# A change to a kernel

A Trainium2 kernel in Tile. Each change is traced through the code before it is run; then its result is given, and at the end why.

## The inputs

From the reference program:

~~~python
kernel_name = 'mk_gnn_ffn_d2_gnn_r32_03c08d'
~~~

The reference program's inputs, by name, type and shape:

~~~text
x: float32 [3125, 256]
src: int32 [50000]
dst: int32 [50000]
L0_gnn_weight: float32 [256, 256]
L0_gnn_bias: float32 [256]
L0_ffn_gamma: float32 [256]
L0_ffn_beta: float32 [256]
L0_ffn_Wr: float32 [256, 8]
L0_ffn_br: float32 [8]
L0_ffn_W1: float32 [8, 256, 512]
L0_ffn_b1: float32 [8, 512]
L0_ffn_W2: float32 [8, 512, 256]
L0_ffn_b2: float32 [8, 256]
L1_gnn_W1: float32 [256, 256]
L1_gnn_b1: float32 [256]
L1_gnn_W2: float32 [256, 256]
L1_gnn_b2: float32 [256]
L1_gnn_W3: float32 [256, 256]
L1_gnn_b3: float32 [256]
L1_ffn_router_w: float32 [32, 256]
L1_ffn_router_b: float32 [32]
L1_ffn_W1: float32 [32, 256, 64]
L1_ffn_b1: float32 [32, 64]
L1_ffn_W2: float32 [32, 64, 256]
L1_ffn_b2: float32 [32, 256]
~~~

## The kernel

This version passes the check below. Parts that the changes do not touch are left out, as marked.

~~~python
import heapq
import math
from contextlib import ExitStack
from types import SimpleNamespace
import concourse.bass as bass
import concourse.tile as tile
from concourse import mybir
from concourse._compat import with_exitstack
F32 = mybir.dt.float32
F32R = mybir.dt.float32r
F16 = mybir.dt.float16
BF16 = mybir.dt.bfloat16
I32 = mybir.dt.int32
U32 = mybir.dt.uint32
AF = mybir.ActivationFunctionType
OP = mybir.AluOpType
AX = mybir.AxisListType
PSUM = bass.MemoryType.PSUM
DRAM = bass.MemoryType.DRAM
N = 3125
D = 256
E = 50000
NB = 25
NP = 3128
WD = 20
EPS = 1e-5
CH = [256] * 12 + [56]
CW = 256
ND = (8, 7, 7, 7)
NDA = max(ND)
DEV = 5
def ends(e):
    u = min(max(e / E, 0), 1)
    return N * u * u, 2 * N * u * math.sqrt(u * (1 - u) / E)
def at_column(c):
    u = math.sqrt(c / N)
    return E * u, math.sqrt(E * u * (1 - u))
def sparse_tiles():
    m, d = at_column(256 * min(ND))
    n = math.ceil((E - m + DEV * d + 160) / 128)
    t = []
    for i in range(n):
        (c0, d0), (c1, d1) = (ends(E - 128 * (n - k)) for k in (i, i + 1))
        lo = math.floor(c0 - DEV * d0) - 1
        t.append((lo, min(math.ceil(c1 + DEV * d1) + 2, NP) - lo))
    for i in range(0, n, TB):
        w = max(x[1] for x in t[i:i + TB])
        t[i:i + TB] = [(min(lo, NP - w), w) for lo, _ in t[i:i + TB]]
    return t
TB = 4
NGB = 12
SP = sparse_tiles()
NS = len(SP)
ES = E - 128 * NS
NO = next(t for t in range(NS) if SP[t][0] >= 256 * NDA)
EA = ES + 128 * NO
def edge_groups():
    def width(e, k):
        s = N * ((min(e + k, E) / E) ** 2 - (e / E) ** 2)
        return math.ceil(s + 4 * s / math.sqrt(k)) + 1
# ... lines 61 to 71 left out
GR = edge_groups()
NG = len(GR)
GE = 20
GS = next(g for g in range(NG) if GR[g][1] == 1)
KA = 2
ORDER = []
# ... lines 78 to 83 left out
POS = {t: i for i, (g, t) in enumerate(ORDER)}
GORD = [g for g, t in ORDER if t == GR[g][0] + GR[g][1] - 1]
NA = len(ORDER)
ET = NA + NS - NO
ETP = -(-ET // GE) * GE
ETX = ETP + NO
FC = 256 * NDA + 112
ZC = FC + WD
BC = ZC + 2 * D
CS = BC + TB * 59
E0, H0, PG0, P0 = 8, 512, 256, 32
E1, H1, PG1, P1 = 32, 64, 128, 56
L0, L1 = 28, 40
RW = 260
SPARE = 3200
XR = SPARE + 256
W1C = 2 * H0 + 4
W2C = 4 * D
ZK = 2048.0
@with_exitstack
def gnn_moe_kernel(ctx: ExitStack, tc: tile.TileContext, io, dbg=None):
    nc = tc.nc
    dbg = dbg or {}
    V, S, G, T = nc.vector, nc.scalar, nc.gpsimd, nc.tensor
    ctx.enter_context(tc.manual_schedule())
    big = ctx.enter_context(tc.tile_pool(name="big", bufs=1))
    cst = ctx.enter_context(tc.tile_pool(name="cst", bufs=1))
    dr = ctx.enter_context(tc.tile_pool(name="dr", bufs=1, space=DRAM))
    AP_ = big.tile([128, NB, WD + NP], F16, name="A")
    A = AP_[:, :, WD:]
    X1 = dr.tile([XR, D], F32, name="X1")
    ZS = [dr.tile([NB, 128, 2 * D], F16, name=f"ZS{i}") for i in range(2)]
    R0 = dr.tile([P0 * PG0, RW], F32, name="R0")
    SPR = dr.tile([128, RW], F32, name="SPR")
    R1 = dr.tile([P1 * PG1, RW], F32, name="R1")
    W1S = dr.tile([E0, 128, W1C], F32, name="W1S")
    W2S = dr.tile([E0, 128, W2C], F32, name="W2S")
    def zslot(k):
        return A[:, k, ZC:ZC + 2 * D].rearrange("p (t d) -> p t d", t=2)
    def xslot(k):
        return xl_ if k == NB - 1 else zslot(k + 1).rearrange("p a b -> p (a b)").bitcast(F32)
    def rows_of(j):
        return 128 if j < NB - 1 else NP - 128 * (NB - 1)
    def valid_of(j):
        return 128 if j < NB - 1 else N - 128 * (NB - 1)
    few = cst.tile([128, 16], F32, name="few")
    mdeg, ih, iy, sh, half, pf, one32, mh_ = (few[:, i:i + 1] for i in range(8))
    wg = few[:, 8:10]
    ioh = cst.tile([128, 128], F16, name="ioh")
    with tc.tile_pool(name="tmp", bufs=1) as tmp:
        it = tmp.tile([128, 128], I32, name="it")
        G.iota(it, pattern=[[1, 128]], base=0, channel_multiplier=0)
        V.tensor_copy(ioh, it)
        pi = tmp.tile([128, 1], I32, name="pi")
        G.iota(pi, pattern=[[0, 1]], base=0, channel_multiplier=1)
        V.tensor_copy(pf, pi)
    ident = cst.tile([128, 128], F32, name="ident")
    V.tensor_scalar(ident, ioh[:, :128], pf, None, op0=OP.is_equal)
    ident16 = cst.tile([128, 128], F16, name="ident16")
    V.tensor_copy(ident16, ident)
    tri = cst.tile([128, 128], F16, name="tri")
    V.tensor_scalar(tri, ioh[:, :128], pf, None, op0=OP.is_gt)
    badi = cst.tile([1, 4], I32, name="badi")
    xl_ = cst.tile([128, D], F32, name="xlast")
    mv0 = cst.tile([128, NB, 2], F32, name="mv0")
    c16 = cst.tile([128, 2], F16, name="c16")
# ... lines 150 to 153 left out
    spacer = cst.tile([1, 1], F32, name="spacer")
    V.memset(mh_, -0.5)
    mhalf = mh_.to_broadcast([128, NB])
    ids = cst.tile([128, NB], I32, name="ids")
    G.iota(ids, pattern=[[128, NB]], base=0, channel_multiplier=1)
    gam = cst.tile([128, 4], F32, name="gam")
    wr = cst.tile([128, 2, E0], F32, name="wr")
    rw = cst.tile([128, 2, E1], F32, name="rw")
    brb = cst.tile([128, E0], F32, name="brb")
    rbb = cst.tile([128, E1], F32, name="rbb")
    deg = cst.tile([128, NB], F32, name="deg")
    post = cst.tile([128, NB], F32, name="post")
    dinv = cst.tile([128, NB], F32, name="dinv")
    G.memset(half, 0.5)
    st0 = {}
    sc = cst.tile([128, 48], F32, name="sc")
    sci = cst.tile([128, 8], I32, name="sci")
    nsc = [0]
    def scalar_col():
        nsc[0] += 1
        return sc[:, nsc[0] - 1:nsc[0]]
    def pow2(bound):
        s, si = scalar_col(), scalar_col()
        t = sci[:, 0:4]
        V.tensor_scalar(t[:, 0:1], bound.bitcast(I32), 23, None, op0=OP.logical_shift_right)
        V.tensor_scalar(t[:, 1:2], t[:, 0:1], 20.0, -1.0, op0=OP.max, op1=OP.mult)
        V.tensor_scalar(t[:, 2:3], t[:, 1:2], 268.0, None, op0=OP.add)
        V.tensor_scalar(s.bitcast(I32), t[:, 2:3], 23, None, op0=OP.logical_shift_left)
        V.tensor_scalar(t[:, 3:4], t[:, 2:3], -1.0, 254.0, op0=OP.mult, op1=OP.add)
        V.tensor_scalar(si.bitcast(I32), t[:, 3:4], 23, None, op0=OP.logical_shift_left)
        return s, si
    def all_max(col, ps, name="psm"):
        p = ps.tile([128, 512], F32, name=name)[:, :128]
        T.transpose(p, col.to_broadcast([128, 128]), ident)
        r = scalar_col()
        V.tensor_reduce(r, p, axis=AX.X, op=OP.max)
        return r
    def abs_max(r, ap):
        V.tensor_reduce(r, ap, axis=AX.X, op=OP.max, apply_absolute_value=True)
    steps, cur, seq = [0.0], [0.0], [0]
    todo = []
    def later(n, f, *a):
        seq[0] += 1
        heapq.heappush(todo, (cur[0] + n, seq[0], f, a))
    def advance(g):
        for dt in g:
            later(dt, advance, g)
            return
    def spawn(n, f, *a):
        later(n, lambda: advance(f(*a)))
    def tick(n=1.0):
        steps[0] += n
        while todo and todo[0][0] <= steps[0]:
            t, _, f, a = heapq.heappop(todo)
            cur[0] = t
            f(*a)
        cur[0] = steps[0]
    def drain():
        while todo:
            tick(max(todo[0][0] - steps[0], 0.01))
    LA = 7
    with tc.tile_pool(name="ab", bufs=1) as ab, \
         tc.tile_pool(name="aw", bufs=LA + 3) as aw, \
         tc.tile_pool(name="ah", bufs=10) as ahp, \
         tc.tile_pool(name="wp", bufs=2) as wp, \
         tc.tile_pool(name="aps", bufs=2, space=PSUM) as aps, \
         tc.tile_pool(name="aps1", bufs=1, space=PSUM) as aps1:
        key = ab.tile([128, ETX], F32, name="key")
        sT = key.bitcast(I32)
        nc.sync.dma_start(sT, io["srcT"])
        t2 = ab.tile([128, ETX], F32, name="t2")
        nc.scalar.dma_start(t2.bitcast(I32), io["dstT"])
        eo = ab.tile([128, ETX], F32, name="eo")
        nc.sync.dma_start(eo.bitcast(I32), io["eo"].to_broadcast([128, ETX]))
        ep = ab.tile([128, ETX], F32, name="ep")
        nc.scalar.dma_start(ep.bitcast(I32), io["ep"].to_broadcast([128, ETX]))
        wdt = ab.tile([128, ETX], F16, name="wdt")
        nc.sync.dma_start(wdt, io["wdt"].to_broadcast([128, ETX]))
        t = wp.tile([128, 512], F32, name="w")
# ... lines 233 to 239 left out
        iok = ab.tile([128, NB * WD], F16, name="iok")
        iot = ab.tile([128, 128, TB], F16, name="iot")
        V.tensor_copy(iot, ioh[:, :, None].to_broadcast([128, 128, TB]))
        it = wp.tile([128, 512], F32, name="w").bitcast(I32)[:, :NB * WD]
        G.iota(it, pattern=[[1, NB * WD]], base=0, channel_multiplier=0)
        V.tensor_copy(iok, it)
        zer = ab.tile([128, WD], F16, name="zer")
        V.memset(zer, 0.0)
        t1 = ab.tile([128, ETX], F32, name="t1")
        slo = ab.tile([128, ETX], F16, name="slo")
        khi = ab.tile([128, 2, ETX], F16, name="khi")
        kp, shi = khi[:, 0], khi[:, 1]
        dst = ab.tile([128, ETX], F32, name="dst")
        sti = ab.tile([1, ETX], I32, name="sti")
# ... lines 254 to 280 left out
        def bad():
            m = ab.tile([128, 8], F32, name="bad")
# ... lines 283 to 306 left out
        ini = ab.tile([128, RW], F32, name="ini")
        G.memset(ini, 0.0)
        G.iota(ini[:, RW - 1:RW].bitcast(I32), pattern=[[0, 1]], base=SPARE, channel_multiplier=1)
        ini1 = ab.tile([128, RW], F32, name="ini1")
# ... lines 311 to 316 left out
        def spare(i):
            q = P0 // 4
            G.dma_start(R0.rearrange("(g s p) c -> s p g c", p=128, s=2)[i % 2, :, i // 2 * q:(i // 2 + 1) * q],
                        (ini, ini1)[i % 2][:, None, :RW].to_broadcast([128, q, RW]))
        for i in range(8):
            later(2 + 5 * i, spare, i)
        def stats(k):
            b = ab.tile([128, 6], F32, name="bnx")
            V.bn_stats(b, xslot(k))
            V.bn_aggr(mv0[:, k], b)
        OH, BH, DH, RH = {}, {}, {}, {}
        RB = 4
        def regs(eng, i, n):
            return nc.values_load_multi_w_load_instructions(
                sti[0:1, i:i + n], engines=(eng.engine,), min_val=0, max_val=FC + WD - min(g[4] for g in GR),
                skip_runtime_bounds_check_because="columns are held below FC")[1]
        def window(v, g):
            return AP_[:, :, bass.ds(v, GR[g][4])]
        def hots(b):
            lo, n = b * TB, min(TB, ET - b * TB)
            o = ahp.tile([128, 128, TB], F16, name="o")
            V.tensor_tensor(o[:, :, :n], iot[:, :, :n], slo[:, None, lo:lo + n].to_broadcast([128, 128, n]), op=OP.is_equal)
            d = ahp.tile([128, 2, NB, TB], F16, name="d")
            q = 0 if lo < NA else 1
            V.tensor_tensor(d[:, q:, :, :n], iot[:, None, :NB, :n].to_broadcast([128, 2 - q, NB, n]),
                            khi[:, q:, None, lo:lo + n].to_broadcast([128, 2 - q, NB, n]), op=OP.is_equal)
            for i in range(n):
                t = ORDER[lo + i][1] if lo + i < NA else lo + i
                OH[t], BH[t], DH[t] = o[:, :, i], d[:, 0, :, i], d[:, 1, :, i]
        def hot(g, t):
            n = NB * GR[g][4]
            r = aw.tile([128, NB * WD], F16, name="r")
            V.tensor_scalar(r[:, :n], iok[:, :n], key[:, POS[t]:POS[t] + 1], None, op0=OP.is_equal)
            RH[t] = r[:, :n]
        pieces = [(i, e, k) for e in range(E0) for k in range(2) for i in range(2)]
        pb1 = aps1.tile([128, 2, E0 * 4], F32, name="pb1")
        nrm = ab.tile([128, 2, 2 * E0], F32, name="nrm")
        def piece(i, e, k):
            x = wp.tile([128, 512], F32, name="w")
            nc.sync.dma_start(x, io["w1" if i == 0 else "w2"][e, :, k * 512:(k + 1) * 512])
            yield 12
            j = ab.tile([128, 512], BF16, name="junk")
            S.activation(j, x, AF.Square, accum_out=nrm[:, i, 2 * e + k:2 * e + k + 1])
            if i == 0:
                for c in range(4):
                    T.matmul(pb1[:, k, e * 4 + c:e * 4 + c + 1], x[:, c * 128:(c + 1) * 128], gam[:, 2 + k:3 + k],
                             start=True, stop=True)
                    yield 0.5
            elif e == E0 - 1 and k == 1:
                yield 2
                yield from bound(0)
                yield from bound(1)
        for n, q in enumerate(pieces):
            spawn(40 + 8.2 * n, piece, *q)
        b1t = ab.tile([128, E0 * 4], F32, name="b1t")
        nc.scalar.dma_start(b1t.rearrange("p (e c) -> p e c", e=E0), io["b1"].rearrange("e p c -> p e c"))
        loc = ab.tile([128, 8], F32, name="loc")
        wbd = [scalar_col(), scalar_col()]
        wsc = []
        def bound(i):
            p = aps.tile([128, 512], F32, name="pl")[:, :2 * E0]
            T.matmul(p, one32.to_broadcast([128, 128]), nrm[:, i], start=True, stop=True)
            yield 2
            V.tensor_reduce(wbd[i], p, axis=AX.X, op=OP.max)
            V.tensor_scalar(wbd[i], wbd[i], 2.0, None, op0=OP.mult)
            yield 1
            G.tensor_tensor(wbd[i], wbd[i], half, op=OP.pow)
            if i == 0:
                abs_max(loc[:, 2:3], gam[:, 0:2])
                V.tensor_add(b1t, b1t, pb1[:, 0])
                V.tensor_add(b1t, b1t, pb1[:, 1])
                abs_max(loc[:, 3:4], b1t)
                nc.sync.dma_start(W1S[:, :, 2 * H0:].rearrange("e p c -> p e c"), b1t.rearrange("p (e c) -> p e c", e=E0))
                yield 4
                gmax = all_max(loc[:, 2:3], aps, "pl")
                bmax = all_max(loc[:, 3:4], aps, "pl")
                yield 4
                V.tensor_mul(wbd[0], wbd[0], gmax)
                wsc.append(pow2(wbd[0]))
                V.tensor_scalar(loc[:, 4:5], wbd[0], 16.0, bmax, op0=OP.mult, op1=OP.add)
                s, si = pow2(loc[:, 4:5])
                st0["si"] = si
                V.tensor_copy(sh, s)
                V.tensor_scalar(ih, wsc[0][1], 1.0 / ZK, None, op0=OP.mult)
                V.tensor_scalar(wg, gam[:, 0:2], wsc[0][0], None, op0=OP.mult)
                pr = aps.tile([128, 512], F32, name="pl")[:, :E0]
                for k in range(2):
                    T.matmul(pr, gam[:, 2 + k:3 + k].to_broadcast([128, 128]), wr[:, k], start=k == 0, stop=k == 1)
                yield 4
                V.tensor_add(brb, brb, pr)
                for k in range(2):
                    V.tensor_scalar(wr[:, k], wr[:, k], gam[:, k:k + 1], 1.0 / ZK, op0=OP.mult, op1=OP.mult)
            else:
                yield 4
                wsc.append(pow2(wbd[1]))
                V.tensor_mul(iy, st0["si"], wsc[1][1])
        pdeg = aps1.tile([128, NB], F32, name="pdeg")
# ... lines 414 to 418 left out
        for idx in range(-LA, len(ORDER)):
# ... lines 420 to 430 left out
            if t == t0:
                pcur[g] = aps.tile([128, 512], F32, name="ph" if g >= GS else "pl", bufs=3 if g >= GS else 2)[:, :NB * w]
# ... lines 433 to 437 left out
            if edge:
                u0, m = GR[g + 1][:2]
                for u in range(u0, u0 + m):
                    T.matmul(p.rearrange("p (a b) -> p a b", b=w)[:, :, w - 1], OH[u], BH[u], start=False,
                             stop=last and u == u0 + m - 1)
            if last:
                p = p.rearrange("p (a b) -> p a b", b=w)
# ... lines 445 to 447 left out
                else:
                    if fl % RB == 0:
                        va = regs(S, fl, min(RB, NG - KA - fl))
                    S.activation(window(va[fl % RB], g), p, AF.Copy)
                fl += 1
            if idx == 50:
                spawn(0, bad)
            tick()
        for k in range(NB):
            (nc.sync if k % 2 == 0 else nc.scalar).dma_start(xslot(k), io["x"][k * 128:(k + 1) * 128])
# ... lines 458 to 463 left out
        for k in range(NB):
            stats(k)
        drain()
        V.tensor_scalar(deg, pdeg, 1.0, None, op0=OP.max)
        kb = A[:, NB - 2, CS:CS + NS]
        V.tensor_sub(kb[:, NO:], dst[:, NA:ET], ep[:, NA:ET])
# ... lines 470 to 473 left out
        with tc.If(again > 0):
            AP2 = AP_.rearrange("p a b -> p (a b)")
            V.memset(AP2, 0.0)
            dR = wp.tile([128, 4, 128], I32, name="w")
            nc.sync.dma_start(dR, io["dstR"])
            dF = wp.tile([128, 4, 128], F32, name="w")
            V.tensor_copy(dF, dR)
            amin = ab.tile([128, 4], F32, name="amin")
            V.tensor_reduce(amin, dF, axis=AX.X, op=OP.min)
            pa = aps.tile([128, 512], F32, name="ph", bufs=3)
            for j in range(4):
                T.transpose(pa[:, j * 128:(j + 1) * 128], amin[:, j:j + 1].to_broadcast([128, 128]), ident)
            dst, ep, eo, t1, t2, shi, sti, key = (t[:, :ETP] for t in (dst, ep, eo, t1, t2, shi, sti, key))
            V.tensor_copy(ep, pa[:, :ETP])
            V.tensor_sub(dst, dst, ep)
            mrel = ab.tile([128, 1], F32, name="mrel")
            V.tensor_reduce(mrel, dst, axis=AX.X, op=OP.max)
            mra = all_max(mrel, aps, "pl")
            npi = ab.tile([1, 4], I32, name="npi")
            V.tensor_scalar(npi[:, 0:1], mra[0:1], 1.0 / WD, 0.5 / WD + 0.501, op0=OP.mult, op1=OP.add)
            pc = ab.tile([128, 1], F32, name="pc")
            V.memset(pc, 0.0)
            npr = nc.values_load(npi[0:1, 0:1], min_val=1, max_val=NP // WD + 2)
            with tc.For_i(0, npr, 1):
# ... lines 498 to 508 left out
                with tc.For_i(0, ETP, GE) as i:
                    for u in range(GE):
                        r = aw.tile([128, NB * WD], F16, name="r")
                        V.tensor_scalar(r, iok, key[:, bass.ds(i + u, 1)], None, op0=OP.is_equal)
                        o = aw.tile([128, 128], F16, name="o1", bufs=2)
                        V.tensor_tensor(o, ioh, slo[:, bass.ds(i + u, 1)].to_broadcast([128, 128]), op=OP.is_equal)
                        p = aps.tile([128, 512], F32, name="ph", bufs=3)[:, :NB * WD]
                        T.matmul(p, o, r, start=True, stop=True)
                        s = aw.tile([128, NB * WD], F16, name="r")
# ... lines 518 to 524 left out
    SZ = 1024.0
    Y = 0.4
    def split_w(pool, xl, i, w):
        wh = pool.tile([128, 2, D], F32R, name="gwh")
        wl = pool.tile([128, 2, D], F32R, name="gwlo")
        f = xl.tile([128, 2, D], F32, name="x")
        nc.sync.dma_start(f, io["gw"][i])
        b = pool.tile([128, D], F32, name="gbb")
        nc.sync.dma_start(b, io["gbias"][i].to_broadcast([128, D]))
        yield 8
        S.activation(wh, f, AF.Copy)
        yield 2
        V.tensor_sub(wl, f, wh.bitcast(F32))
        w.extend((wh, wl, b))
    pclk = [0.0]
    def pool_busy(n):
        pclk[0] = max(pclk[0], cur[0]) + n
        return pclk[0] - cur[0]
    def open_pools(st, dense):
        P = SimpleNamespace(dense=dense)
        for name, bufs, space in (("zp", NB if dense else 0, None), ("gb", 0 if dense else NGB, None),
                                  ("xl", 3 if dense else 4, None), ("gw", 1, None), ("ev", 1 if dense else 3, None),
                                  ("wk", 2, None), ("rwp", 2 if dense else 3, None), ("pg", 2, PSUM), ("sp", 2, PSUM), ("pw", 2, PSUM),
                                  ("px", 1, PSUM)):
            if bufs:
                setattr(P, name, st.enter_context(tc.tile_pool(name=name, bufs=bufs, **({"space": space} if space else {}))))
        P.evs = 1 if dense else 3
        return P
    def ztile(P, k):
        return P.zp.tile([128, 2, D], F16, name="z") if P.dense else zslot(k)
    def make_z(P, table, deg, zs):
        t = P.rwp.tile([128, 2, RW], F32, name="row")[:, 0]
        mv = t[:, :2 * NB].rearrange("p (k c) -> p k c", c=2)
        rs, nb = (t[:, i * NB:(i + 1) * NB] for i in (2, 3))
        B, fs = 4, {}
        z = [ztile(P, k) for k in range(NB)]
        xs = [t.rearrange("p a b -> p (a b)").bitcast(F32) for t in z]
        for k in range(NB):
            nc.sync.dma_start(xs[k], table[k * 128:(k + 1) * 128])
        def first(k):
            b = P.gw.tile([128, 6], F32, name="bnz", bufs=2)
            V.bn_stats(b, xs[k])
            V.bn_aggr(mv[:, k], b)
        def second(lo):
            hi = min(lo + B, NB)
            a = lambda t: t[:, lo:hi]
            G.tensor_scalar(a(rs), mv[:, lo:hi, 1], EPS, None, op0=OP.add)
            G.tensor_tensor(a(rs), a(rs), a(deg), op=OP.mult)
            G.tensor_tensor(a(rs), a(rs), a(mhalf), op=OP.pow)
            G.tensor_scalar(a(nb), a(rs), -SZ, None, op0=OP.mult)
            G.tensor_scalar(a(rs), a(rs), SZ, None, op0=OP.mult)
            G.tensor_tensor(a(nb), mv[:, lo:hi, 0], a(nb), op=OP.mult)
        def third(k):
            if k % 2 == 0:
                fs[0] = P.xl.tile([128, 2, D], F32, name="x")
            f = fs[0][:, k % 2]
            S.activation(f, xs[k], AF.Identity, scale=rs[:, k:k + 1], bias=nb[:, k:k + 1])
            S.activation(z[k][:, 0], f, AF.Copy)
            V.tensor_sub(z[k][:, 1], f, z[k][:, 0])
            if not P.dense:
                nc.sync.dma_start(zs[k], z[k].rearrange("p t d -> p (t d)"))
        for k in range(NB + B + 3):
# ... lines 587 to 590 left out
            if k >= B + 3:
                third(k - B - 3)
        return z
    SPB = []
    for t in range(NS):
        lo, wd = SP[t]
        SPB.append(A[:, t // TB, BC + t % TB * wd:BC + (t % TB + 1) * wd])
    def aggregate(P, z, w, epi, nd, gap, table=None, eye=False, zs=None, go=None, on_step=None, both=2):
        evac, pend, turn = set(), [0], [cur[0]]
        st = SimpleNamespace(g=0, n=0, rdy=[], buf={})
        st.opened = opened = set()
        tiles = [t for t in range(NS) if sum(SP[t]) > 256 * nd] if nd < len(CH) else []
        rows = zs.rearrange("k p c -> (k p) c") if zs is not None else None
        sps = {}
        def segments(t):
            lo, wd = SP[t]
            for c in range(nd, len(CH)):
                a, b = max(lo, CW * c), min(lo + wd, CW * c + CH[c])
                if a < b:
                    yield c, a, b
        touch = {c: [t for t in tiles if any(x[0] == c for x in segments(t))] for c in range(nd, len(CH))}
        def collect(c, ps):
# ... lines 613 to 618 left out
            ah = P.ev.tile([128, 2, CW], F32R, name="ah")[:, :, :cw]
            al = P.ev.tile([128, 2, CW], F32R, name="al")[:, :, :cw]
# ... lines 621 to 629 left out
            if table is not None:
                x = P.xl.tile([128, 2, D], F32, name="x")
                nc.sync.dma_start(x[:n, :len(js)], table[js[0] * 128:js[0] * 128 + n * len(js)].rearrange("(i p) d -> p i d", p=n))
            p = P.pw.tile([128, 2, D], F32, name="pw")
# ... lines 634 to 640 left out
        def gather():
            while st.g < min(len(tiles), st.n + NGB) and pclk[0] <= steps[0] + 3 and go(0):
                t = tiles[st.g]
                b = st.buf[t] = P.gb.tile([128, 2, D], F16, name="g")
                G.memset(spacer, 0.0)
                G.indirect_dma_start(out=b.rearrange("p t d -> p (t d)"), out_offset=None, in_=rows,
                                     in_offset=bass.IndirectOffsetOnAxis(ap=sidx[:, t:t + 1], axis=0))
                st.rdy.append(steps[0] + pool_busy(2.5) + 6)
                st.g += 1
        def begin(c):
            while c - 2 >= nd and c - 2 not in evac:
                tick(0.5)
            sps[c] = P.sp.tile([128, 2, CW], F32, name="sp")
# ... lines 654 to 685 left out
        for c, k in turns:
# ... lines 687 to 689 left out
            if k == 0:
                while c >= 2 and c - 2 not in evac:
                    tick(0.5)
                ps[c] = P.pg.tile([128, 2, CW], F32, name="pg")
# ... lines 694 to 709 left out
    rt = ctx.enter_context(tc.tile_pool(name="rt", bufs=1))
    pexs = [(rt.tile([128, (P0, P1)[i]], F32, name=f"pex{i}"), rt.tile([1, 64], I32, name=f"pei{i}")) for i in range(2)]
    def either(f):
        n, most = nsc[0], 0
        for dense in (False, True):
            most, nsc[0] = max(most, nsc[0]), n
            with tc.If(nc.values_load(badi[0:1, 0:1], min_val=0, max_val=1) > 0 if dense else
                       nc.values_load(badi[0:1, 0:1], min_val=0, max_val=1) < 1):
                steps[0] = cur[0] = pclk[0] = 0.0
                with ExitStack() as st:
                    f(open_pools(st, dense))
        nsc[0] = max(most, nsc[0])
    class Router:
        def __init__(self, pool, ne, page, npages, picks, bias, pex, pei):
            self.ne, self.page, self.npages, self.picks, self.bias = ne, page, npages, picks, bias
            f = lambda name, n=ne, t=F32: pool.tile([128, n], t, name=f"{name}{ne}")
# ... lines 726 to 730 left out
            self.nid = pool.tile([128, len(CH), ne], F16, name=f"nid{ne}")
            self.new = pool.tile([128, len(CH), ne], F16, name=f"new{ne}")
# ... lines 733 to 736 left out
        def top(self, wk, ps, nb, n, st):
            ne, pk = self.ne, self.picks
            l = wk.tile([128, 2, ne], F32, name="l", bufs=1)[:n, :nb]
# ... lines 740 to 742 left out
            m8 = wk.tile([128, 2, 8], F32, name="m8", bufs=1)
            i8 = wk.tile([128, 2, 8], U32, name="i8", bufs=1)
# ... lines 745 to 750 left out
            fi = wk.tile([128, pk, 2], F32, name="fi", bufs=1)
            V.tensor_copy(fi[:n, :, :nb], i8[:n, :nb, :pk].rearrange("p i k -> p k i"))
            yield Y
            h = wk.tile([128, pk, 2, ne], F16, name="hot")
# ... lines 755 to 759 left out
        def place(self, wk, ps, hot, nb, n, st):
# ... lines 761 to 763 left out
            if pk == 2:
                mask = wk.tile([128, 2, ne], F16, name="mask", bufs=1)
# ... lines 766 to 782 left out
            t = lambda name, *sh, ty=F32: wk.tile([128, *sh], ty, name=name, bufs=1)
# ... lines 784 to 833 left out
            si = wk.tile([128, pk, 2], I32, name="si")
            V.tensor_copy(si[:n, :, :nb], sf[:n, :, :nb])
            st["si"] = si
        def table(self, wk, xl, ps):
            m = len(CH) * self.ne
            nid, new = (t.rearrange("p s e -> p (s e)") for t in (self.nid, self.new))
            a = xl.tile([128, 2, D], F32, name="x")[:, 0].bitcast(F16)[:, :m]
            b = xl.tile([128, 2, D], F32, name="x")[:, 0].bitcast(F16)[:, :m]
# ... lines 842 to 845 left out
            pe = wk.tile([128, 1], F32, name="pe", bufs=1)
# ... lines 847 to 853 left out
    def scatter(table, where, rows, before):
        G.memset(spacer, 0.0)
        ins = G.indirect_dma_start(out=table, out_offset=bass.IndirectOffsetOnAxis(ap=where, axis=0),
                                   in_=rows, in_offset=None)
        for o in before:
            tc.declare_no_dep(ins.ins, o.ins, reason="distinct rows")
        before.append(ins)
        pool_busy(2.6)
    def transposed(px, get, nb, n):
        pt = px.tile([128, 2, 256], F32, name="pt")
        for i in range(nb):
            for h in range(2):
                T.transpose(pt[:, h, i * 128:i * 128 + n], get(i)[:, h * 128:(h + 1) * 128], ident[:n, :n])
        steps[0] += 0.95 * nb
        return pt
    def logits(ps, xt, w, ne, nb, n):
        for i in range(nb):
            for h in range(2):
                T.matmul(ps[:n, i * ne:(i + 1) * ne], xt[:, h, i * 128:i * 128 + n], w[:, h], start=h == 0, stop=h == 1)
        steps[0] += nb
    def row_stats(wk, u, nb, n, m):
        b = wk.tile([128, 2, 6], F32, name="bn6", bufs=1)
        for i in range(nb):
            V.bn_stats(b[:n, i], u[:n, i])
            yield 0.8
        for i in range(nb):
            V.bn_aggr(m[:n, i], b[:n, i])
        yield Y
    def z_of_x(P, zs, also):
        t = P.rwp.tile([128, 2, RW], F32, name="row")[:, 0]
        rs, nb = t[:, :NB], t[:, NB:2 * NB]
        V.tensor_scalar(rs, mv0[:, :, 1], 1.0 / SZ ** 2, EPS / SZ ** 2, op0=OP.mult, op1=OP.add)
        V.tensor_mul(rs, rs, deg)
        z, fs = [], {}
        for k in range(NB):
            for lo, hi in ((0, 3), (3, 9), (9, NB)):
                if k == lo:
                    G.tensor_tensor(rs[:, lo:hi], rs[:, lo:hi], mhalf[:, lo:hi], op=OP.pow)
                    G.tensor_tensor(nb[:, lo:hi], mv0[:, lo:hi, 0], rs[:, lo:hi], op=OP.mult)
                    G.tensor_scalar(nb[:, lo:hi], nb[:, lo:hi], -1.0, None, op0=OP.mult)
            z.append(zslot(k))
            if k % 2 == 0:
                fs[0] = P.xl.tile([128, 2, D], F32, name="x")
            f = fs[0][:, k % 2]
            S.activation(f, xslot(k), AF.Identity, scale=rs[:, k:k + 1], bias=nb[:, k:k + 1])
            S.activation(z[k][:, 0], f, AF.Copy)
            V.tensor_sub(z[k][:, 1], f, z[k][:, 0])
            nc.sync.dma_start(zs[k], z[k].rearrange("p t d -> p (t d)"))
            also(k)
        return z
    def first_conv(P):
        gw, xl, wk, rwp, px = P.gw, P.xl, P.wk, P.rwp, P.px
        nd = len(CH) if P.dense else ND[0]
        pind = px.tile([128, 512], F32, name="psm")
        V.memset(pind[:, :NB], 0.0)
        def one_hots(b):
            if b * TB < NS:
                n, wd = min(TB, NS - b * TB), SP[b * TB][1]
                V.tensor_tensor(A[:, b, BC:BC + n * wd].rearrange("p (t c) -> p t c", t=n),
                                ioh[:, None, :wd].to_broadcast([128, n, wd]),
                                kb[:, b * TB:b * TB + n, None].to_broadcast([128, n, wd]), op=OP.is_equal)
        z = make_z(P, io["x"], deg, None) if P.dense else z_of_x(P, ZS[0], one_hots)
        r0 = Router(gw, E0, PG0, P0, 2, brb, *pexs[0])
        w = []
        for j in range(min(2 * nd, NB)):
# ... lines 919 to 923 left out
        def others():
            c0 = CW * nd
            for lo in range(c0, NP, 512):
                hi = min(lo + 512, NP)
                ts = [t for t in range(NS) if SP[t][0] < hi and sum(SP[t]) > lo]
                pr = P.sp.tile([128, 2, CW], F32, name="sp").rearrange("p a b -> p (a b)")
# ... lines 930 to 934 left out
                row = xl.tile([128, 2, D], F32, name="x").rearrange("p a b -> p (a b)")
# ... lines 936 to 965 left out
        def halves(n):
            i, e, c = n // 4 % 2, n // 8, n % 4
            f = xl.tile([128, D], F32, name="f", bufs=1 if P.dense else 2)
            nc.sync.dma_start(f, io["w1" if i == 0 else "w2"][e, :, c * D:(c + 1) * D])
            yield 5
            b = xl.tile([128, 2, D], F16, name="wb", bufs=1 if P.dense else 2)
# ... lines 972 to 981 left out
        def epi0(js, p, x):
            nb, n, nv, j0 = len(js), rows_of(js[0]), valid_of(js[0]), js[0]
            u = xl.tile([128, 2, D], F32, name="x")
# ... lines 985 to 990 left out
            m = wk.tile([128, 2, 2], F32, name="m", bufs=1)
            yield from row_stats(wk, u, nb, n, m)
            nc.sync.dma_start(X1[j0 * 128:j0 * 128 + nb * n].rearrange("(i p) d -> p i d", p=n), u[:n, :nb])
            r = wk.tile([128, 3, 2], F32, name="r", bufs=1)
# ... lines 995 to 1002 left out
            zf = xl.tile([128, 2, D], F32, name="x")
# ... lines 1004 to 1006 left out
            row = rwp.tile([128, 2, RW], F32, name="row")
# ... lines 1008 to 1014 left out
            xt = xl.tile([128, 2, 256], F32, name="x")
# ... lines 1016 to 1018 left out
            ps = px.tile([128, 2, 256], F32, name="pt").rearrange("p a b -> p (a b)")
# ... lines 1020 to 1024 left out
            d = wk.tile([128, 2, 2], F32, name="d", bufs=1)
# ... lines 1026 to 1035 left out
            ps = px.tile([128, 512], F32, name="psm")
# ... lines 1037 to 1046 left out
        r0.table(wk, xl, px.tile([128, 512], F32, name="psm"))
    either(first_conv)
    with tc.tile_pool(name="ww", bufs=2) as ww, tc.tile_pool(name="mr", bufs=2) as mr, \
         tc.tile_pool(name="mx", bufs=2) as mx, tc.tile_pool(name="mh", bufs=2) as mh, \
         tc.tile_pool(name="pt", bufs=1, space=PSUM) as ptp, tc.tile_pool(name="ph", bufs=4, space=PSUM) as php, \
         tc.tile_pool(name="py", bufs=2, space=PSUM) as pyp:
        WA, WB, WT, RWS, XT, HT = {}, {}, {}, {}, {}, {}
        dep = []
        def expert(table, p, n, most):
            return nc.values_load_multi_w_load_instructions(
                table[0:1, p:p + n], engines=(nc.sync.engine,), min_val=0, max_val=most,
                skip_runtime_bounds_check_because="an expert's number is a position in a row of all the experts")[1]
        def rows0(p):
            RWS[p] = mr.tile([128, 2, RW], F32, name="rw_", bufs=3)
            nc.sync.dma_start(RWS[p], R0[p * PG0:(p + 1) * PG0].rearrange("(s p) c -> p s c", p=128))
        def first0(p):
            WA[p] = ww.tile([128, W1C], F32, name="w1")
            e, = expert(pexs[0][1], p, 1, E0 - 1)
            nc.sync.dma_start(WA[p], W1S[bass.ds(e, 1)].rearrange("a p c -> p (a c)"))
        def second0(p):
            w2 = ww.tile([128, W2C], F32, name="w2")
            e, = expert(pexs[0][1], p, 1, E0 - 1)
            nc.sync.dma_start(w2, W2S[bass.ds(e, 1)].rearrange("a p c -> p (a c)"))
            b2 = mr.tile([128, D], F32, name="b2")
            nc.sync.dma_start(b2, io["b2"][bass.ds(e, 1)].to_broadcast([128, D]))
            WB[p] = w2, b2
        def turn0(p):
            rw_ = RWS.pop(p)
            z = rw_[:, :, :D].bitcast(F16).rearrange("p s (t d) -> p s t d", t=2)
            pt = ptp.tile([128, 2, 2, 256], F16, name="pt")
# ... lines 1077 to 1080 left out
            x = mx.tile([128, 2, 2, 256], F16, name="xh", bufs=3)
# ... lines 1082 to 1084 left out
            wt = mr.tile([128, 4, 2], F32, name="wt", bufs=6)
# ... lines 1086 to 1092 left out
        def up0(p):
# ... lines 1094 to 1096 left out
            hh = mh.tile([128, 2, 4, 256], F16, name="hh")
            for c in range(4):
                ph = php.tile([128, 512], F32, name="ph")[:, :256]
                for i, (k, a, b) in enumerate([(k, a, b) for k in range(2) for a, b in ((0, 0), (0, 1), (1, 0))]):
                    T.matmul(ph, wv[:, a, k, c * 128:(c + 1) * 128], x[:, b, k], start=i == 0, stop=i == 5)
                g = mh.tile([128, 256], F32, name="g")
# ... lines 1103 to 1106 left out
        def down0(p):
# ... lines 1108 to 1110 left out
            py = pyp.tile([128, 2, D], F32, name="py")
# ... lines 1112 to 1114 left out
            o = mx.tile([128, 2, D], F32, name="o")
# ... lines 1116 to 1148 left out
    def other_convs(P):
        gw, xl, wk, rwp, px = P.gw, P.xl, P.wk, P.rwp, P.px
# ... lines 1151 to 1162 left out
        def ones_norm(i):
            ps = px.tile([128, 512], F32, name="psm")
            w = xl.tile([128, 2, D], F32, name="x")
            nc.sync.dma_start(w, io["gw"][i])
            yield 8
            wa = xl.tile([128, 2, D], F32, name="x").rearrange("p a b -> p (a b)").bitcast(F16)[:, :2 * D]
# ... lines 1169 to 1176 left out
        def layer(i, z):
# ... lines 1178 to 1181 left out
            if not last:
                zmax = gw.tile([128, NB], F32, name=f"zmax{i}")
                V.memset(zmax, 0.0)
            def before():
# ... lines 1186 to 1190 left out
                ds_ = st_["ds"] = gw.tile([128, NB], F32, name="ds")
# ... lines 1192 to 1201 left out
                if not last:
# ... lines 1203 to 1208 left out
                    st_["dn"] = gw.tile([128, NB], F32, name="dn")
# ... lines 1210 to 1216 left out
            def on_step(c, k, opened):
                begun[0] = opened
                if c == nd - 1:
                    passed.add(k)
            def free(k):
                if P.dense:
                    return len(passed) == NB
                return k in passed and (k // 2 < nd or k // 2 in begun[0])
            def epi(js, p, x):
                nb, n, j0 = len(js), rows_of(js[0]), js[0]
                u = xl.tile([128, 2, D], F32, name="x")
# ... lines 1228 to 1237 left out
                else:
                    out = xl.tile([128, 2, D], F32, name="x").bitcast(F16).rearrange("p i (t d) -> p i t d", t=2)
# ... lines 1240 to 1270 left out
            def epi_last(js, u, x):
                nb, n, nv, j0 = len(js), rows_of(js[0]), valid_of(js[0]), js[0]
                row = rwp.tile([128, 2, RW], F32, name="row")
                V.scalar_tensor_tensor(row[:n, :nb, :D], u[:n, :nb], 0.0, x[:n, :nb], op0=OP.max, op1=OP.add)
                yield 1.5
                m = wk.tile([128, 2, 2], F32, name="m", bufs=1)
                yield from row_stats(wk, row[:, :, :D], nb, n, m)
                r = wk.tile([128, 2], F32, name="r")
# ... lines 1279 to 1287 left out
                xn = xl.tile([128, 2, D], F32, name="x")
# ... lines 1289 to 1295 left out
                xt = xl.tile([128, 2, 256], F32, name="x")
# ... lines 1297 to 1299 left out
                ps = px.tile([128, 2, 256], F32, name="pt").rearrange("p a b -> p (a b)")
# ... lines 1301 to 1304 left out
                ps = px.tile([128, 512], F32, name="psm")
# ... lines 1306 to 1317 left out
        def spare(i):
            q = P1 // 7
            nc.sync.dma_start(R1.rearrange("(g p) c -> p g c", p=128)[:, i * q:(i + 1) * q],
                              SPR[:, None, :].to_broadcast([128, q, RW]))
# ... lines 1322 to 1327 left out
        r1.table(wk, xl, px.tile([128, 512], F32, name="psm"))
# ... lines 1329 to 1332 left out
    with tc.tile_pool(name="ww", bufs=8) as ww, tc.tile_pool(name="mr", bufs=6) as mr, \
         tc.tile_pool(name="mx", bufs=3) as mx, tc.tile_pool(name="mo", bufs=4) as mo, \
         tc.tile_pool(name="pt", bufs=2, space=PSUM) as ptp, tc.tile_pool(name="ph", bufs=2, space=PSUM) as php, \
         tc.tile_pool(name="py", bufs=2, space=PSUM) as pyp:
        W, RWS, XN, XT, HT = {}, {}, {}, {}, {}
        outs = []
        hts = []
        for i in range(3):
            h = mx.tile([128, 128], F32, name=f"ht{i}", bufs=1)
            V.memset(h[H1:H1 + 1], 1.0)
            hts.append(h)
        EB = 4
        def load1(p):
            if p % 2 == 0:
                t = mr.tile([128, 2, RW], F32, name="rw_")
# ... lines 1348 to 1352 left out
            w1 = ww.tile([128, 2, H1], F32, name="w1")
            nc.sync.dma_start(w1, io["m1"][bass.ds(e, 1)].rearrange("a p (k h) -> p (a k) h", k=2))
            w2 = ww.tile([H1 + 1, D + 1], F32, name="w2")
            nc.sync.dma_start(w2, io["m2"][bass.ds(e, 1)].rearrange("a p c -> p (a c)"))
            W[p] = (w1, w2)
        def norm1(p):
            XN[p] = mx.tile([128, D], F32, name="xn")
            S.activation(XN[p], RWS[p][:, :D], AF.Identity, scale=RWS[p][:, D:D + 1], bias=RWS[p][:, D + 1:D + 2])
        def turn1(p):
            pt = ptp.tile([128, 2, 128], F32, name="pt")
            x = XN.pop(p)
            for h in range(2):
                T.transpose(pt[:, h], x[:, h * 128:(h + 1) * 128], ident)
            x = mx.tile([128, 2, 128], F32, name="xt")
            S.activation(x, pt, AF.Copy)
            XT[p] = x
        def up1(p):
            ph = php.tile([128, 128], F32, name="ph")
            x = XT.pop(p)
            for k in range(2):
                T.matmul(ph[:H1], W[p][0][:, k], x[:, k], start=k == 0, stop=k == 1)
            h = hts[p % 3]
            S.activation(h[:H1], ph[:H1], AF.Relu, bias=W[p][1][:H1, D:D + 1])
            HT[p] = h
        def down1(p):
            py = pyp.tile([128, D], F32, name="py")
            T.matmul(py, HT[p][:H1 + 1], W[p][1][:, :D], start=True, stop=True)
            o = mo.tile([128, D], F32, name="o")
            V.scalar_tensor_tensor(o, py, 0.0, RWS[p][:, :D], op0=OP.max, op1=OP.add)
            G.memset(spacer, 0.0)
            ins = G.indirect_dma_start(
                out=io["out"], out_offset=bass.IndirectOffsetOnAxis(ap=RWS[p][:, D + 3:D + 4].bitcast(I32), axis=0),
                in_=o, in_offset=None, bounds_check=N - 1, oob_is_err=False)
            for q in outs:
                tc.declare_no_dep(ins.ins, q.ins, reason="distinct rows")
            outs.append(ins)
        AHEAD = 5
        def pages1(lo, hi):
            for i in range(lo - AHEAD - 2, hi + 1):
                if lo <= i + AHEAD + 2 < hi:
                    load1(i + AHEAD + 2)
                if lo <= i + 2 < hi:
                    norm1(i + 2)
                if lo <= i + 1 < hi:
                    turn1(i + 1)
                if lo <= i < hi:
                    up1(i)
                if lo <= i - 1 < hi:
                    down1(i - 1)
# ... lines 1402 to 1406 left out
_OUT = (N, D)
# ... lines 1408 to 1414 left out
    own, before = np.full(ETX, E - 1), np.full(ETX, E - 1)
# ... lines 1416 to 1460 left out
def declare(nc, arrays):
    io = {k: nc.dram_tensor(f"in_{k}", v.shape, mybir.dt.from_np(v.dtype), kind="ExternalInput").ap()
          for k, v in arrays.items()}
    io["out"] = nc.dram_tensor("out_0", _OUT, F32, kind="ExternalOutput").ap()
    return io
def kernel(**inputs):
    import concourse.bacc as _bacc
    from concourse.bass_utils import run_bass_kernel_spmd as _run
    arrays = lay_out(inputs)
    nc = _bacc.Bacc("TRN2", target_bir_lowering=False, num_devices=1)
    io = declare(nc, arrays)
    with tile.TileContext(nc) as tc:
        gnn_moe_kernel(tc, io)
    r = _run(nc, [{f"in_{k}": v for k, v in arrays.items()}], core_ids=[0])
    return r.results[0]["out_0"]
~~~

## The check

Each version is built for the chip and then run in the instruction-level simulator with its race detector on. The run must end, and the outputs must be finite and agree with the reference within bounds. A version can fail by a data race, a semaphore race, a deadlock, NaN or inf, wrong values, a read of memory that it has not written, or a refusal by the build. The simulator fills memory that was never written with NaN and refuses most reads of bytes that still belong to an earlier tile. Tile gives a tile its slot at its first write; tiles of one tag take their slots in the order in which the code first writes them, while other ready work may be reordered; a deadlock over slots is found when the kernel is built.

## Change 1, to the kernel above

~~~diff
--- before.py
+++ after.py
@@ -11,6 +11,7 @@
 F16 = mybir.dt.float16
 BF16 = mybir.dt.bfloat16
 I32 = mybir.dt.int32
+I16 = mybir.dt.int16
 U32 = mybir.dt.uint32
 AF = mybir.ActivationFunctionType
 OP = mybir.AluOpType
@@ -320,10 +321,22 @@
                         (ini, ini1)[i % 2][:, None, :RW].to_broadcast([128, q, RW]))
         for i in range(8):
             later(2 + 5 * i, spare, i)
-        def stats(k):
-            b = ab.tile([128, 6], F32, name="bnx")
-            V.bn_stats(b, xslot(k))
-            V.bn_aggr(mv0[:, k], b)
+        xs = ab.tile([128, 3, NB], F32, name="xs")
+        def load_x(k):
+            to = xl_ if k == NB - 1 else zslot(k + 1).rearrange("p a b -> p (a b)")
+            nc.sync.dma_start(to.bitcast(I16), io["x"][k * 128:(k + 1) * 128].bitcast(I16))
+        def junk():
+            return ab.tile([128, D], BF16, name="junk")
+        def sum_x(k):
+            S.activation(junk(), xslot(k), AF.Copy, accum_out=xs[:, 0, k:k + 1])
+            if k == NB - 1:
+                S.activation(xs[:, 1], xs[:, 0], AF.Copy, scale=-1.0 / D)
+        def square_x(k):
+            S.activation(junk(), xslot(k), AF.Square, bias=xs[:, 1, k:k + 1], accum_out=xs[:, 2, k:k + 1])
+        for k in range(NB):
+            later(10 + 2 * k, load_x, k)
+            later(70 + 4 * k, sum_x, k)
+            later(180 + 4 * k, square_x, k)
         OH, BH, DH, RH = {}, {}, {}, {}
         RB = 4
         def regs(eng, i, n):
@@ -348,24 +361,24 @@
             r = aw.tile([128, NB * WD], F16, name="r")
             V.tensor_scalar(r[:, :n], iok[:, :n], key[:, POS[t]:POS[t] + 1], None, op0=OP.is_equal)
             RH[t] = r[:, :n]
-        pieces = [(i, e, k) for e in range(E0) for k in range(2) for i in range(2)]
+        pieces = [(i, e, k) for i in range(2) for e in range(E0) for k in range(2)]
         pb1 = aps1.tile([128, 2, E0 * 4], F32, name="pb1")
-        nrm = ab.tile([128, 2, 2 * E0], F32, name="nrm")
+        gram = aps1.tile([128, 2, 128], F32, name="gram")
         def piece(i, e, k):
             x = wp.tile([128, 512], F32, name="w")
             nc.sync.dma_start(x, io["w1" if i == 0 else "w2"][e, :, k * 512:(k + 1) * 512])
             yield 12
-            j = ab.tile([128, 512], BF16, name="junk")
-            S.activation(j, x, AF.Square, accum_out=nrm[:, i, 2 * e + k:2 * e + k + 1])
-            if i == 0:
-                for c in range(4):
+            v = x.bitcast(BF16).rearrange("p (c t) -> p c t", t=2)[:, :, 1]
+            for c in range(4):
+                u = v[:, c * 128:(c + 1) * 128]
+                T.matmul(gram[:, i], u, u, start=e + k + c == 0, stop=e == E0 - 1 and k == 1 and c == 3)
+                if i == 0:
                     T.matmul(pb1[:, k, e * 4 + c:e * 4 + c + 1], x[:, c * 128:(c + 1) * 128], gam[:, 2 + k:3 + k],
                              start=True, stop=True)
-                    yield 0.5
-            elif e == E0 - 1 and k == 1:
+                yield 0.5
+            if e == E0 - 1 and k == 1:
                 yield 2
-                yield from bound(0)
-                yield from bound(1)
+                yield from bound(i)
         for n, q in enumerate(pieces):
             spawn(40 + 8.2 * n, piece, *q)
         b1t = ab.tile([128, E0 * 4], F32, name="b1t")
@@ -374,11 +387,15 @@
         wbd = [scalar_col(), scalar_col()]
         wsc = []
         def bound(i):
-            p = aps.tile([128, 512], F32, name="pl")[:, :2 * E0]
-            T.matmul(p, one32.to_broadcast([128, 128]), nrm[:, i], start=True, stop=True)
+            m = ab.tile([128, 128], F32, name="diag")
+            V.tensor_tensor(m, gram[:, i], ident, op=OP.mult)
+            V.tensor_reduce(loc[:, 5:6], m, axis=AX.X, op=OP.max)
+            yield 3
+            p = aps.tile([128, 512], F32, name="pl")[:, :128]
+            T.transpose(p, loc[:, 5:6].to_broadcast([128, 128]), ident)
             yield 2
             V.tensor_reduce(wbd[i], p, axis=AX.X, op=OP.max)
-            V.tensor_scalar(wbd[i], wbd[i], 2.0, None, op0=OP.mult)
+            V.tensor_scalar(wbd[i], wbd[i], 1.1, None, op0=OP.mult)
             yield 1
             G.tensor_tensor(wbd[i], wbd[i], half, op=OP.pow)
             if i == 0:
@@ -453,18 +470,16 @@
             if idx == 50:
                 spawn(0, bad)
             tick()
-        for k in range(NB):
-            (nc.sync if k % 2 == 0 else nc.scalar).dma_start(xslot(k), io["x"][k * 128:(k + 1) * 128])
         for idx in range(NA, ET):
             while made * TB < min(idx + LA + 4, ET):
                 hots(made)
                 made += 1
             T.matmul(pdeg, OH[idx], DH[idx], start=False, stop=idx == ET - 1)
             tick(0.5)
-        for k in range(NB):
-            stats(k)
         drain()
         V.tensor_scalar(deg, pdeg, 1.0, None, op0=OP.max)
+        V.tensor_copy(mv0[:, :, 0], xs[:, 0])
+        V.tensor_copy(mv0[:, :, 1], xs[:, 2])
         kb = A[:, NB - 2, CS:CS + NS]
         V.tensor_sub(kb[:, NO:], dst[:, NA:ET], ep[:, NA:ET])
         V.tensor_sub(kb[:, :NO], dst[:, ETP:], ep[:, ETP:])
@@ -556,7 +571,7 @@
         t = P.rwp.tile([128, 2, RW], F32, name="row")[:, 0]
         mv = t[:, :2 * NB].rearrange("p (k c) -> p k c", c=2)
         rs, nb = (t[:, i * NB:(i + 1) * NB] for i in (2, 3))
-        B, fs = 4, {}
+        B = 4
         z = [ztile(P, k) for k in range(NB)]
         xs = [t.rearrange("p a b -> p (a b)").bitcast(F32) for t in z]
         for k in range(NB):
@@ -575,22 +590,29 @@
             G.tensor_scalar(a(rs), a(rs), SZ, None, op0=OP.mult)
             G.tensor_tensor(a(nb), mv[:, lo:hi, 0], a(nb), op=OP.mult)
         def third(k):
-            if k % 2 == 0:
-                fs[0] = P.xl.tile([128, 2, D], F32, name="x")
-            f = fs[0][:, k % 2]
-            S.activation(f, xs[k], AF.Identity, scale=rs[:, k:k + 1], bias=nb[:, k:k + 1])
-            S.activation(z[k][:, 0], f, AF.Copy)
-            V.tensor_sub(z[k][:, 1], f, z[k][:, 0])
-            if not P.dense:
-                nc.sync.dma_start(zs[k], z[k].rearrange("p t d -> p (t d)"))
-        for k in range(NB + B + 3):
+            pair(P, k, z, lambda j: xs[j], rs, nb, zs)
+        for k in range(NB + 2 * B):
             if k < NB:
                 first(k)
                 if k % B == B - 1 or k == NB - 1:
                     second(k // B * B)
-            if k >= B + 3:
+            if k >= B + 3 and (k - B - 3) % 2 == 0 and k - B - 3 < NB:
                 third(k - B - 3)
         return z
+    def pair(P, k, z, x, rs, nb, zs):
+        n = min(2, NB - k)
+        f = P.xl.tile([128, 2, D], F32, name="x")
+        for i in range(n):
+            S.activation(f[:, i], x(k + i), AF.Identity, scale=rs[:, k + i:k + i + 1], bias=nb[:, k + i:k + i + 1])
+        if P.dense:
+            for i in range(n):
+                S.activation(z[k + i][:, 0], f[:, i], AF.Copy)
+                V.tensor_sub(z[k + i][:, 1], f[:, i], z[k + i][:, 0])
+        else:
+            t = A[:, k:k + n, ZC:ZC + 2 * D].rearrange("p k (t d) -> p k t d", t=2)
+            S.activation(t[:, :, 0], f[:, :n], AF.Copy)
+            V.tensor_sub(t[:, :, 1], f[:, :n], t[:, :, 0])
+            nc.sync.dma_start(zs[k:k + n].rearrange("k p (t d) -> p k t d", t=2), t)
     SPB = []
     for t in range(NS):
         lo, wd = SP[t]
@@ -882,24 +904,18 @@
     def z_of_x(P, zs, also):
         t = P.rwp.tile([128, 2, RW], F32, name="row")[:, 0]
         rs, nb = t[:, :NB], t[:, NB:2 * NB]
-        V.tensor_scalar(rs, mv0[:, :, 1], 1.0 / SZ ** 2, EPS / SZ ** 2, op0=OP.mult, op1=OP.add)
+        V.tensor_scalar(rs, mv0[:, :, 1], 1.0 / D / SZ ** 2, EPS / SZ ** 2, op0=OP.mult, op1=OP.add)
         V.tensor_mul(rs, rs, deg)
-        z, fs = [], {}
-        for k in range(NB):
-            for lo, hi in ((0, 3), (3, 9), (9, NB)):
+        z = [zslot(k) for k in range(NB)]
+        for k in range(0, NB, 2):
+            for lo, hi in ((0, 4), (4, 10), (10, NB)):
                 if k == lo:
                     G.tensor_tensor(rs[:, lo:hi], rs[:, lo:hi], mhalf[:, lo:hi], op=OP.pow)
                     G.tensor_tensor(nb[:, lo:hi], mv0[:, lo:hi, 0], rs[:, lo:hi], op=OP.mult)
-                    G.tensor_scalar(nb[:, lo:hi], nb[:, lo:hi], -1.0, None, op0=OP.mult)
-            z.append(zslot(k))
-            if k % 2 == 0:
-                fs[0] = P.xl.tile([128, 2, D], F32, name="x")
-            f = fs[0][:, k % 2]
-            S.activation(f, xslot(k), AF.Identity, scale=rs[:, k:k + 1], bias=nb[:, k:k + 1])
-            S.activation(z[k][:, 0], f, AF.Copy)
-            V.tensor_sub(z[k][:, 1], f, z[k][:, 0])
-            nc.sync.dma_start(zs[k], z[k].rearrange("p t d -> p (t d)"))
+                    G.tensor_scalar(nb[:, lo:hi], nb[:, lo:hi], -1.0 / D, None, op0=OP.mult)
+            pair(P, k, z, xslot, rs, nb, zs)
             also(k)
+            also(k + 1)
         return z
     def first_conv(P):
         gw, xl, wk, rwp, px = P.gw, P.xl, P.wk, P.rwp, P.px
~~~

### Trace

1. The hunks, in order.
 - `I16` is added.
 - `stats` goes. `xs` [128,3,25] F32, `load_x`, `junk`, `sum_x` and `square_x` come, queued at 10+2k, 70+4k and 180+4k.
 - `pieces` becomes i-outermost. `nrm` goes and a PSUM tile `gram` [128,2,128] comes. `piece` multiplies bf16 high halves.
 - `bound` takes the diagonal of `gram`, via tag `diag` and `loc[:, 5:6]`. The factor 2.0 becomes 1.1.
 - The late x loads and `stats` calls go. `mv0` is copied from `xs`.
 - `make_z` and `z_of_x` work in pairs through `pair`, with one DMA for two slots.

2. Does PSUM still fit? `aps` has "pl" with 2 buffers and "ph" with 3. `aps1` has `pb1` and `pdeg`, and now `gram` (1024 bytes, one bank). That is 2+3+1+1+1 = 8 of 8. No further tag is printed. `bad`, `degrees` and lines 414 to 418 are left out, so the sum holds for printed tags only.

3. SBUF: `xs` adds 300 bytes and `diag` 512, while `junk` drops from 1024 to 512 and `nrm` (128) goes. Growth is about 200 bytes, too small to pursue.

4. Do the two `gram` groups damage each other in their shared bank? Piece n issues its matmuls at 52+8.2n to 53.5+8.2n. Piece 15 ends group 0 at about 176.5, and piece 16 first multiplies at 183.2. `start` for group 1 clears the bank's written bits but, as the Trainium skill's PSUM page states, not the data. Group 0 has already had its last matmul. `bound(0)` reads `gram[:, 0]` at about 179, ahead of piece 16 in code order, and Tile serializes same-bank accesses of two engines in one tensor. Within a group the flags are right: start only at e=k=c=0, stop only at e=7, k=1, c=3. The `pb1` matmuls between them are in another bank.

5. Operands: `x.bitcast(BF16)` is [128,1024]. The view `(c t)` with index 1 gives 512 columns of step 2, the upper half of each float. `u` is [128,128], used as both stationary and moving operand, and the output is fp32 [128,128]. `V.tensor_tensor(m, gram[:, i], ident)` has only one PSUM input, which is legal.

6. Does tag "w" with two buffers hold? Piece n reads its tile last at +13.5 and piece n+2 writes at +16.4. Yes.

7. Could the earlier `bound(0)` starve tag "pl"? It now runs around 179 to 197, inside the main loop where multi-tile groups use "pl". Its transpose tile is held over `yield 2`, and `pr` over `yield 4`. `gmax` and `bmax` each emit their reduce directly after the transpose. One open group plus one held tile is two slots. The next group starts after the previous one is evacuated if groups run one after another. `ORDER` is left out, so this is a residual risk only. A V reduce depends on a transpose already issued, so no cycle appears in printed lines.

8. Is the new bound sound? Diagonal m sums squares over partitions, e, k and four chunks, so it covers the squared norm of any w1 column across both k halves. The later factor 16 is the norm of a normalized 256-vector, so `16 * wbd * gmax + bmax` bounds a hidden unit. Truncation to bf16 loses under 0.8% of a value, under 1.6% squared; 1.1 covers it. For w2 it bounds each entry. `pow2` brings the bound to between 2^14 and 2^15, below the F16 maximum. `pb1` is complete at `bound(0)`, since all i=0 pieces precede it. `bound(1)` runs from about 310 and finds `wsc[0]` and `st0["si"]` set.

9. Are the early x loads overwritten? `load_x(k)` fills columns from ZC in slot k+1. The register bound is FC+WD−min width, so a window ends at most at A column FC+20−min width, below ZC = FC+20. The printed whole-A memset is inside the `If`, which came after the x load before too; its tail is left out. Other initial zeroing of A is not printed. Shapes: 256 floats become 512 int16 on both sides, no cast.

10. Statistics: `load_x` ends being queued at 58, `sum_x` runs 70 to 166, the negated mean is made at k=24, and squares run 180 to 276. All are before the end of `drain()`, which precedes the copies to `mv0`. `accum_out` gets no prior clear here, nor did `nrm` in any printed line. `mv0[..., 0]` is a sum and `mv0[..., 1]` a sum of squared deviations. `z_of_x` divides by D in both places, so the scaling agrees. `junk` is only written, by ACT.

11. Does a pair overwrite x before reading it? `xslot(k)` is `zslot(k+1)`. For k=0, x(0) and x(1) are read from slots 1 and 2 into `f`, then slots 0 and 1 are written. Slot 2, holding x(1), is written only by pair 2. For k=12, slots 13 and 14 are read, and 12 and 13 written. For k=24, n=1, `xl_` is read and slot 24 (x(23), used in pair 22) is written. In `make_z`, each x lies in its own z slot and both reads come first.

12. Loop ends: in `make_z`, pair 0 runs at k=7 after `second(0)`, so `rs[1]` exists; pair 24 runs at k=31 of 33. The `z_of_x` breaks 0, 4 and 10 are even, so each is reached. `also(25)` asks `100 < NS`: (12137+479+160)/128 gives 99.8, so NS=100 and the call does nothing. The odd final `f` is read only as `f[:, :1]`, which was written.

13. The paired DMA: source `p k t d` is [128,n,2,256] and destination `k p (t d) -> p k t d` has the same shape and dtype. Partitions are dim 0 on the SBUF side.

14. Weighing: no printed line gives a fault. The riskiest new access is the early x load under the moving windows, closed by `max_val=FC + WD - min(...)` against `ZC = FC + WD`. The full PSUM and the "pl" timing leave some doubt in unseen lines. The forecast is a pass.

Verdict before the run: it passes the check (chance of passing: 75 in 100).

### Result

The version passed the check.

## Why change 1 passed

A near version produced NaN or inf:

~~~text
NonfiniteError: in_x has 1038 nan elements, 1.5838623046875%
~~~

From that version to this one (the hunks that bear on the fault; 4 others are left out):

~~~diff
--- before.py
+++ after.py
@@ -12,4 +12,5 @@
 BF16 = mybir.dt.bfloat16
 I32 = mybir.dt.int32
+I16 = mybir.dt.int16
 U32 = mybir.dt.uint32
 AF = mybir.ActivationFunctionType
@@ -323,6 +324,6 @@
         xs = ab.tile([128, 3, NB], F32, name="xs")
         def load_x(k):
-            to = xl_.bitcast(F16) if k == NB - 1 else zslot(k + 1).rearrange("p a b -> p (a b)")
-            nc.sync.dma_start(to, io["x"][k * 128:(k + 1) * 128].bitcast(F16))
+            to = xl_ if k == NB - 1 else zslot(k + 1).rearrange("p a b -> p (a b)")
+            nc.sync.dma_start(to.bitcast(I16), io["x"][k * 128:(k + 1) * 128].bitcast(I16))
         def junk():
             return ab.tile([128, D], BF16, name="junk")
~~~

The place where it could most easily have broken is the early x load. `load_x` moves fp32 rows as pairs of 2-byte elements, and the dtype named for those halves decides what the checker sees. Here both sides are integers: `nc.sync.dma_start(to.bitcast(I16), io["x"][k * 128:(k + 1) * 128].bitcast(I16))`. An integer has no NaN pattern, and with one dtype on both sides the bytes are copied without a cast. `sum_x`, `square_x` and `pair` then read them back through `xslot(k)` as F32.

The near version issued the same copy with `.bitcast(F16)`. Its message, `in_x has 1038 nan elements, 1.5838623046875%`, names the DRAM input. The percentage makes the checked view 65536 elements: 128 rows of 512 halves, one `load_x` block. Half of a float, taken as F16, is NaN whenever its five exponent bits are all ones and the fraction is not zero. About 1/32 of random low halves do that, so about 1/64 of all halves, near 1.58%. The floats were finite. The rule comes from the message: the checker tests a DMA's source under the dtype of its access pattern.

The other risk, pairing the slots, holds because `pair` fills `f` from `x(k)` and `x(k + 1)` before it writes slots k and k+1.

On a chip. No chip run of this version is shown, and a pass in the simulator leaves that open.

The trace in hindsight. The forecast was right. Step 9 decided it in part: "256 floats become 512 int16 on both sides, no cast" is the line that keeps the load right, though the step did not ask what another 2-byte dtype would do. Steps 11 to 13 close the pairing.

Step 9, "ZC = FC+20", recounts: FC = 256·8+112 = 2160, ZC = 2180. Step 2's eight banks stand.

Step 4's schedule, "13.5" in step 6 and 12's 99.8 recount as given.



The pass settles, for the checker, step 7's doubt over "pl" and step 2's full PSUM, which rested on left-out lines, as did step 9's initial zeroing of A.

To carry over. When a copy of fp32 data is reinterpreted as 2-byte elements, check that both sides use an integer dtype: a checker that tests a DMA's source for NaN reads float halves as F16 values.
